# A change to a kernel

A Trainium2 kernel in raw Bass. Each change is traced through the code before it is run; then its result is given, and at the end why.

## The inputs

From the reference program:

~~~python
kernel_name = 'mk_rec_standalone_d1_rec_r8_c4a14f'
~~~

The reference program's inputs, by name, type and shape:

~~~text
r_edge_index: int32 [2, 125000]
r_cate_features: int32 [5, 125000]
L0_rec_cont_features: float32 [8, 125000]
L0_rec_node_emb: float32 [62500, 64]
L0_rec_cate_table: float32 [1250, 64]
L0_rec_Wc: float32 [320, 64]
L0_rec_bc: float32 [64]
L0_rec_ln1_g: float32 [64]
L0_rec_ln1_b: float32 [64]
L0_rec_bn_g: float32 [8]
L0_rec_bn_b: float32 [8]
L0_rec_Wq: float32 [8, 64]
L0_rec_bq: float32 [64]
L0_rec_ln2_g: float32 [64]
L0_rec_ln2_b: float32 [64]
L0_rec_Wm: float32 [128, 64]
L0_rec_bm: float32 [64]
L0_rec_ln3_g: float32 [64]
L0_rec_ln3_b: float32 [64]
L0_rec_Wf: float32 [192, 1]
L0_rec_bf: float32 [1]
~~~

## The kernel

This version passes the check below. Parts that the changes do not touch are left out, as marked.

~~~python
import concourse.bass as bass
from concourse import mybir
from contextlib import ExitStack
import numpy as np
N = 62500
D = 64
E = 125000
OFF = 1250
CATE = 5
CONT = 8
LAYERS = 3
EPS = 1e-5
P = 125
COLS = E // P
HI = N // P
HALF = COLS // 2
TOP = 8
ROUND = 2 * TOP
ROUNDS_MAX = -(-HALF // TOP)
RS = 12
LISTW = (ROUNDS_MAX + 1) * ROUND
FILL_SRC = -float(2 ** 25)
FILL_DST = -float(2 ** 25) + 65534.0
SB = 1000
TILES = SB // P
NSB = E // SB
BLK = 500
NB = SB // BLK
KT = OFF // P
NKT = CATE * KT
RING = 10
GR = 4
TB = BLK // P
PRIME = 1
GSTEP = 10
XROWS = 6 * CONT
XPARTS = ((0, 0), (0, 1), (0, 2), (1, 0), (1, 1), (2, 0))
F_MAX = 13
def rec_kernel(nc, src_e, dst_e, cate, cont, node_emb, tableT, Wc, bc, ln1_g, ln1_b, bn_g, bn_b,
               Wq6, partmask, bq, ln2_g, ln2_b, Wm, bm, ln3_g, ln3_b, Wf, bf, y):
    f32, bf16, f16, i32 = mybir.dt.float32, mybir.dt.bfloat16, mybir.dt.float16, mybir.dt.int32
    ALU, ACT, AX = mybir.AluOpType, mybir.ActivationFunctionType, mybir.AxisListType
    RMAX = bass.bass_isa.ReduceOp.max
    ds = bass.ds
    ctx = ExitStack()
    with ctx:
        def sb(name, shape, dt=f32):
            return ctx.enter_context(nc.sbuf_tensor(name, shape, dt))
        def sem(name):
            return ctx.enter_context(nc.semaphore(name))
        cate16_d = nc.dram_tensor("cate16_d", [NSB, CATE * SB], f16, kind="Internal").ap()
        cxp_d = [nc.dram_tensor(f"cxp{k}_d", [NSB, CONT * SB], bf16, kind="Internal").ap() for k in range(3)]
        u_d = [nc.dram_tensor(f"u{l}_d", [N, 4], f32, kind="Internal").ap() for l in range(LAYERS)]
        out_d = nc.dram_tensor("out_d", [N, 2], f32, kind="Internal").ap()
        yd_d = nc.dram_tensor("yd_d", [E, 1], f32, kind="Internal").ap()
        def views(area):
            at = [0]
            def take(shape, dt=f32):
                words = int(np.prod(shape[1:])) * (2 if dt in (f16, bf16) else 4) // 4
                v = area[0:shape[0], at[0]:at[0] + words]
                at[0] += words
                assert at[0] <= area.shape[1], (at[0], area.shape)
                if dt != f32:
                    v = v.bitcast(dt)
                if len(shape) > 2:
                    names = "abcd"[:len(shape) - 1]
                    v = v.rearrange(f"p ({' '.join(names)}) -> p {' '.join(names)}", **dict(zip(names, shape[1:])))
                return v
            return take
        wide = sb("wide", [128, 15500])
        take = views(wide)
        cont_f = take([P, CONT, SB])
        cate_i = take([P, CATE * SB], i32)
        cate_h = take([P, CATE * SB], f16)
        take = views(wide)
        take([P, CONT * SB])
        cont_part = take([P, CONT, SB], bf16)
        take = views(wide)
        tabT = take([D, OFF])
        Tf = take([P, KT, CATE, D])
        take = views(wide)
        onehot = [take([P, SB], f16) for _ in range(RING)]
        cate_b = [take([P, CATE, SB], f16) for _ in range(2)]
        lo_part = [take([D, BLK]) for _ in range(NB)]
        SD = [take([128, BLK]) for _ in range(NB)]
        R = [take([128, BLK]) for _ in range(NB)]
        cx = [take([XROWS, SB], bf16) for _ in range(2)]
        listmem = sb("listmem", [P, 5 * LISTW])
        take = views(listmem)
        col_key = take([P, 2, HALF])
        valid = take([P, COLS], i32)
        dst_f = take([P, COLS])
        packed = views(listmem)([P, 5, LISTW], i32)
        CH = 20
        NCH = HI // CH
        nodemem = sb("nodemem", [P, 2 * CH * D])
        take = views(nodemem)
        nchunk = [take([P, CH, D]) for _ in range(2)]
# ... lines 99 to 142 left out
        bstat = sb("bstat", [P, 4, CONT])
        sqj = sb("sqj", [P, SB])
        bnp = sb("bnp", [P, 2, CONT])
        onesm = sb("onesm", [P, P])
        pidx_i = sb("pidx_i", [P, 1], i32)
        pidx = sb("pidx", [P, 1])
        wc = sb("wc", [D, CATE, D])
        wsum = sb("wsum", [128, 8])
        T16 = sb("T16", [P, KT, CATE, 2 * D], f16)
        bcb = sb("bcb", [P, D])
        tmax = sb("tmax", [128, 2])
        sc_i = sb("sc_i", [128, 2], i32)
# ... lines 155 to 159 left out
        bqr = sb("bqr", [1, D])
        one1 = sb("one1", [1, 1])
        bqc = sb("bqc", [128, 1])
# ... lines 163 to 173 left out
        X = [[sb(f"X{q}{b}", [128, BLK]) for b in range(NB)] for q in range(2)]
        SQ = [sb(f"SQ{b}", [128, BLK]) for b in range(NB)]
        ZB = [sb(f"ZB{b}", [P, TB, D + 1]) for b in range(NB)]
        ZQ = [sb(f"ZQ{b}", [P, TB, D]) for b in range(NB)]
        var3 = sb("var3", [P, COLS])
        num3 = sb("num3", [P, COLS])
        bank = [ctx.enter_context(nc.psum_tensor(f"bank{k}", [128, 512], f32)) for k in range(8)]
        psA = [[bank[2 * q + b] for b in range(NB)] for q in range(2)]
        acc = [bank[4], bank[5]]
        psCV, psZ = bank[6], bank[7]
        psT, psX, psO, psS = [bank[0], bank[1]], [bank[2], bank[3]], [bank[4], bank[5]], bank[6]
        s_ends, s_cate, s_cont, s_par, s_tabT = sem("ends_loaded"), sem("cate_loaded"), sem("cont_loaded"), sem("params_loaded"), sem("tabT_loaded")
        s_w4 = sem("w4_loaded")
        s_nch = [sem(f"nodes_loaded{k}") for k in range(2)]
        s_iota, s_dve, s_id = sem("iotas_ready"), sem("dve_chain"), sem("ident_ready")
        s_xt, s_xs, s_xo = sem("nodes_transposed"), sem("nodesT_copied"), sem("nodes_projected")
        s_cmax, s_call, s_nr = sem("counts_ready"), sem("counts_reduced"), sem("rounds_ready")
        s_cateh, s_cxp, s_store = sem("cate16_ready"), sem("features_part_ready"), sem("scratch_stored")
        s_bs, s_bt, s_bsq, s_sqs, s_bv = sem("bn_sums"), sem("bn_totals"), sem("bn_centred"), sem("bn_squares"), sem("bn_sqrt")
        s_wc, s_tps, s_tev = sem("wc_ready"), sem("T_product"), sem("T_copied")
        s_tmax, s_tall, s_bqp, s_bqd = sem("tmax_ready"), sem("tmax_reduced"), sem("bq_ready"), sem("bq_column")
# ... lines 195 to 210 left out
        s_sslot, s_sg, s_sout = sem("src_slots_ready"), [sem("s_gathered0"), sem("s_gathered1")], sem("ys_copied")
        s_own = {e: sem(f"carries_waits_{e}") for e in ("dve", "pool", "sp", "pe")}
        t_cate = [sem(f"t_cate_loaded{q}") for q in range(2)]
        t_cx = [sem(f"t_cx_loaded{q}") for q in range(2)]
# ... lines 215 to 224 left out
        BACK = TOP + PRIME
        block = ctx.enter_context(nc.Block())
        def rows(v, n, parts):
            return v.rearrange("(o c) -> o c", o=1).broadcast_to([parts, n])
        NPAR = 17
        PASS_SB = RS + 2
        TAIL = 1 + len(passes) * PASS_SB
        def schedule(eng, body, between):
            body(0, 0, 0, prev=False)
            for n in range(len(passes)):
                i0 = 1 + n * PASS_SB
                with eng.Fori(0, RS // 2) as it:
                    body(2 * it + i0, 1, it + i0 // 2, graph=(n, 2 * it))
                    body(2 * it + (i0 + 1), 0, it + (i0 + 1) // 2, graph=(n, 2 * it + 1))
                between(n)
                body(i0 + RS, 1, (i0 + RS) // 2, nodes=n)
                body(i0 + RS + 1, 0, (i0 + RS + 1) // 2)
            with eng.Fori(0, (NSB - TAIL - 2) // 2) as it:
                body(2 * it + TAIL, 1, it + TAIL // 2)
                body(2 * it + (TAIL + 1), 0, it + (TAIL + 1) // 2)
            body(NSB - 2, 1, (NSB - 2) // 2)
            body(NSB - 1, 0, (NSB - 1) // 2, last=True)
        @block.sync
        def _(sp):
            sp.dma_start(cate_i, cate).then_inc(s_cate, 16)
            sp.dma_start(cont_f, cont.rearrange("s (c k) -> s c k", c=CONT)).then_inc(s_cont, 16)
            def par(dst, src):
                sp.dma_start(dst, src).then_inc(s_par, 16)
            par(wc[:, :, :], Wc.rearrange("d (c k) -> d c k", c=CATE))
            par(bcb[:, :], rows(bc, D, P))
            par(bnp[:, 0, :], rows(bn_g, CONT, P))
            par(bnp[:, 1, :], rows(bn_b, CONT, P))
            par(wq6[:, :], Wq6)
            par(pmask[:, :], partmask)
            par(bqr[:, :], rows(bq, D, 1))
            for k, (g, b) in enumerate(((ln1_g, ln1_b), (ln2_g, ln2_b))):
                par(g12[D * k:D * k + D, :], g.rearrange("(c o) -> c o", o=1))
                par(b12[D * k:D * k + D, :], b.rearrange("(c o) -> c o", o=1))
            par(wm[:, 0:D], Wm)
            for k, v in enumerate((ln3_g, ln3_b, Wf[2 * D:3 * D], bm)):
                par(v3[:, k, :], rows(v, D, 128))
            par(bfb[:, :], rows(bf, 1, P))
            sp.wait_ge(s_cateh, 1)
            sp.dma_start(cate16_d, cate_h).then_inc(s_store, 16)
            for k in range(3):
                sp.wait_ge(s_cxp, k + 1)
                sp.dma_start(cxp_d[k].rearrange("s (c k) -> s c k", c=CONT), cont_part).then_inc(s_store, 16)
            sp.wait_ge(s_store, 64)
            sp.dma_start(tabT, tableT).then_inc(s_tabT, 16)
            def load(i, q):
                sp.dma_start(cate_b[q],
                             cate16_d[ds(i, 1), :].broadcast_to([P, CATE * SB]).rearrange("p (c k) -> p c k", c=CATE)).then_inc(t_cate[q], 16)
                for g, (a, _) in enumerate(XPARTS):
                    sp.dma_start(cx[q][g * CONT:(g + 1) * CONT, :],
                                 cxp_d[a][ds(i, 1), :].rearrange("o (c k) -> (o c) k", c=CONT)).then_inc(t_cx[q], 16)
            sp.wait_ge(s_prep, 1)
            load(0, 0)
            load(1, 1)
            def body(i, q, u, prev=True, graph=None, nodes=None, last=False):
                if not prev or last:
                    return
                sp.wait_ge(t_oh, i * NKT)
                sp.sem_inc(s_own["sp"], 1)
                sp.wait_ge(t_C, i * NB)
                sp.sem_inc(s_own["sp"], 1)
                load(i + 1, 1 - q)
            schedule(sp, body, lambda n: None)
            sp.wait_ge(s_y, 1)
            sp.dma_start(y, ys[:, :]).then_inc(s_out, 16)
            sp.wait_ge(s_out, 16)
        @block.gpsimd
        def _(pool):
            G = nc.gpsimd
# ... lines 298 to 301 left out
            pool.wait_ge(s_id, 1)
            G.affine_select(out=ident[:, :], in_=ident[:, :], compare_op=ALU.not_equal, fill=1.0, base=0,
                            pattern=[[-1, P]], channel_multiplier=1).then_inc(s_id, 1)
            pool.wait_ge(s_cmax, 1)
            G.partition_all_reduce(call[:, :], cmax[:, :], P, RMAX).then_inc(s_call, 1)
            pool.wait_ge(s_tmax, 1)
            G.partition_all_reduce(tmax[:, 1:2], tmax[:, 0:1], 128, RMAX).then_inc(s_tall, 1)
            pool.wait_ge(s_nr, 1)
            rounds = pool.value_load(nround[0:1, 1:2], min_val=RS, max_val=ROUNDS_MAX)
            def gather(out, table, index, done):
                G.indirect_dma_start(out=out, out_offset=None, in_=table,
                                     in_offset=bass.IndirectOffsetOnAxis(index, 0)).then_inc(done, 16)
            for l in range(LAYERS):
                k = passes[l + 1]
                pool.wait_ge(s_umax, l + 1)
                G.partition_all_reduce(umax[:, 1:2], umax[:, 0:1], P, RMAX).then_inc(s_uall, 1)
                pool.wait_ge(s_utab, l + 1)
                pool.dma_start(u_d[l].rearrange("(p h) k -> p h k", p=P), utab).then_inc(s_ust, 16)
# ... lines 320 to 331 left out
            pool.wait_ge(s_outst, 16)
            pool.dma_start(dlast[:, :], out_d[N - 1:N, 1:2].broadcast_to([P, 1])).then_inc(s_dl, 16)
            G.memset(yd[:, :], 0.0).then_inc(s_ydf, 1)
            pool.wait_ge(s_dl, 16)
# ... lines 336 to 372 left out
            def src_out(c, q):
                pool.wait_ge(s_sg[q], (c - q) * (8 * GSTEP))
                pool.sem_inc(s_own["pool"], 1)
                G.tensor_copy(ys[:, ds((c - 2) * GSTEP, GSTEP)], gs[q][:, :, 0]).then_inc(s_sout, 1)
                pool.wait_ge(s_sout, c - 1)
                pool.sem_inc(s_own["pool"], 1)
            NSTEP = COLS // GSTEP
# ... lines 380 to 386 left out
        @block.tensor
        def _(pe):
            mm = nc.tensor.matmul
            for k in range(2):
                pe.wait_ge(s_bs, k + 1)
                mm(psS[0:P, 8 * k:8 * k + CONT], lhsT=onesm[:, :], rhs=bstat[:, k, :], start=True, stop=True).then_inc(s_bt, 1)
            pe.wait_ge(s_id, 2)
            pe.wait_ge(s_w4, 65)
            groups = [(c, g) for c in range(NCH) for g in range(0, CH // 2, 4)]
            def project(m):
                c, g = groups[m]
                npair = min(4, CH // 2 - g)
                pe.wait_ge(s_xs, m + 1)
                for t in range(npair):
                    hi2 = c * CH + 2 * (g + t)
                    o = psO[hi2 * 2 // 500]
                    last = mm(o[0:P, hi2 * 2 % 500:hi2 * 2 % 500 + 4], lhsT=xT[m % 2][:, t * P:(t + 1) * P], rhs=w4[:, :],
                              start=True, stop=True, skip_group_check=True)
                last.then_inc(s_xo, 1)
            for m, (c, g) in enumerate(groups):
                if g == 0:
                    pe.wait_ge(s_nch[c % 2], 16 * (c // 2 + 1))
                if m >= 2:
                    pe.wait_ge(s_xs, m - 1)
                for t in range(min(4, CH // 2 - g)):
                    last = nc.tensor.transpose(psX[m % 2][0:128, t * P:(t + 1) * P],
                                               nchunk[c % 2][:, 2 * (g + t):2 * (g + t) + 2, :].rearrange("p h d -> p (h d)"), ident[:, :])
                last.then_inc(s_xt, 1)
                if m:
                    project(m - 1)
            project(len(groups) - 1)
            pe.wait_ge(s_bqp, 1)
            mm(psS[D:2 * D, 16:17], lhsT=bqr[:, :], rhs=one1[:, :], start=True, stop=True).then_inc(s_bqd, 1)
            pe.wait_ge(s_wc, 1)
            pe.wait_ge(s_tabT, 16)
            for j in range(KT):
                if j >= 2:
                    pe.wait_ge(s_tev, j - 1)
                mm(psT[j % 2][0:P, 0:CATE * D], lhsT=tabT[:, j * P:(j + 1) * P], rhs=wc[:, :, :].rearrange("d c k -> d (c k)"),
                   start=True, stop=True).then_inc(s_tps, 1)
            pe.wait_ge(s_ready, 1)
            pe.wait_ge(s_nr, 1)
            rounds = pe.value_load(nround[0:1, 0:1], min_val=1, max_val=ROUNDS_MAX)
            pe.wait_ge(s_prep, 1)
            def zero_product(c, start):
                return mm(acc[c][0:P, 0:HI], lhsT=zero_l[:, :], rhs=iota16[:, :], start=start, stop=not start,
                          skip_group_check=True)
            def pass_start(n):
                if n:
                    pe.wait_ge(s_accz, n)
                for c in range(2):
                    zero_product(c, True)
# ... lines 439 to 450 left out
            def feature_product(i, q, u, b, prev):
# ... lines 452 to 458 left out
                mm(psCV[D:2 * D, 0:BLK], lhsT=wqx[:, :], rhs=cx[q][:, b * BLK:(b + 1) * BLK],
                   start=True, stop=True).then_inc(t_C, 1)
            def variances(i, b):
                pe.wait_ge(t_sq, i * NB + (b + 1))
                if b == 0:
                    pe.wait_ge(t_Cfree, i * NB + (NB + PRIME))
                else:
                    pe.wait_ge(t_ln, i * NB + (b + PRIME))
                mm(psCV[:, 0:BLK], lhsT=blockones[:, :], rhs=SQ[b][:, :], start=True, stop=True).then_inc(t_V, 1)
            def last_product(i, b):
                pe.wait_ge(t_R, i * NB + (b + 1 + PRIME))
# ... lines 470 to 473 left out
                last.then_inc(t_Z, 1)
            def body(i, q, u, prev=True, graph=None, nodes=None, last=False):
                if not prev:
                    pass_start(0)
                for kt in range(NKT):
                    c, j = kt // KT, kt % KT
                    pe.wait_ge(t_oh, i * NKT + (kt + 1))
                    for b in range(NB):
                        if kt == 0:
                            pe.wait_ge(t_Afree, i * NB + (b + 1))
                        ins = mm(psA[q][b][:, 0:BLK], lhsT=T16[:, j, c, :], rhs=onehot[kt % RING][:, b * BLK:(b + 1) * BLK],
                                 start=kt == 0, stop=kt == NKT - 1)
                        if kt == NKT - 1 and b == 0:
                            ins.then_inc(t_A, 1)
                    ins.then_inc(t_ohfree, 1)
                    if graph and kt % 3 == 2:
                        graph_tile(graph[0], graph[1], kt // 3)
                    if prev and kt in (6, 12):
                        variances(i - 1, int(kt == 12))
                    if kt in (18, 31):
                        feature_product(i, q, u, int(kt == 31), prev)
                    if prev and kt in (25, 34):
                        last_product(i - 1, int(kt == 34))
            def between(n):
                with pe.If(rounds > RS):
                    with pe.Fori(RS, rounds) as r:
                        for t in range(ROUND):
                            graph_tile(n, r, t)
                for c in range(2):
                    ins = zero_product(c, False)
                ins.then_inc(s_pass, 1)
                if n + 1 < len(passes):
                    pass_start(n + 1)
# ... lines 507 to 512 left out
        def _(act):
            A = nc.scalar.activation
            act.dma_start(ends[:, 0, :], src_e).then_inc(s_ends, 16)
            act.dma_start(ends[:, 1, :], dst_e).then_inc(s_ends, 16)
            act.wait_ge(s_w4, 1)
            for k in range(2):
                for c in range(2):
                    act.dma_start(w4[D * k:D * k + D, 2 * k + c:2 * k + c + 1],
                                  Wf[c * D:(c + 1) * D].rearrange("(d o) -> d o", o=1)).then_inc(s_w4, 16)
            for c in range(2):
                act.dma_start(nchunk[c], node_emb[:, c * CH * D:(c + 1) * CH * D].rearrange("p (c d) -> p c d", d=D)).then_inc(s_nch[c], 16)
            for c in range(CONT):
                act.wait_ge(s_bsq, c + 1)
                if c:
                    act.wait_ge(s_sqs, c)
                A(sqj[:, :], cont_f[:, c, :], ACT.Square, accum_out=bstat[:, 1, c:c + 1]).then_inc(s_sqs, 1)
            act.wait_ge(s_bv, 1)
            A(bstat[:, 3, :], bstat[:, 2, :], ACT.Sqrt).then_inc(s_bv, 1)
            per = -(-(CH // 2) // 4)
            for m in range(NCH * per):
                c, g = m // per, m % per
                w = min(4, CH // 2 - 4 * g) * P
                act.wait_ge(s_xt, m + 1)
                if m >= 2:
                    act.wait_ge(s_xo, m - 1)
                A(xT[m % 2][:, 0:w], psX[m % 2][:, 0:w], ACT.Copy).then_inc(s_xs, 1)
                if g == per - 1 and c + 2 < NCH:
                    act.dma_start(nchunk[c % 2], node_emb[:, (c + 2) * CH * D:(c + 3) * CH * D].rearrange("p (c d) -> p c d", d=D)).then_inc(s_nch[c % 2], 16)
            act.wait_ge(s_nr, 1)
            rounds = act.value_load(nround[0:1, 0:1], min_val=1, max_val=ROUNDS_MAX)
            act.wait_ge(s_prep, 1)
            def feature_evac(i, q, b, prev=True):
                act.wait_ge(t_C, i * NB + (b + 1))
                if prev:
                    act.wait_ge(t_xn, (i - 1) * NB + PRIME)
                A(X[q][b][D:2 * D, :], psCV[D:2 * D, 0:BLK], ACT.Identity, bias=bqc[D:2 * D, :]).then_inc(t_Cfree, 1)
            def lo_copy(i, q, b):
                if b == 0:
                    act.wait_ge(t_A, i + 1)
                else:
                    act.wait_ge(t_ohfree, i * NKT + (NKT + RING))
                act.wait_ge(t_x, i * NB + PRIME)
                A(lo_part[b], psA[q][b][D:2 * D, 0:BLK], ACT.Copy, scale=sc_i[0:D, 0:1].bitcast(f32)).then_inc(t_lo, 1)
            def square(i, q, b):
                act.wait_ge(t_x, i * NB + (b + 1 + PRIME))
                act.wait_ge(t_Cfree, i * NB + (b + 1 + PRIME))
                act.wait_ge(t_V, i * NB + PRIME)
                A(SQ[b][:, :], X[q][b][:, :], ACT.Square).then_inc(t_sq, 1)
            def rstd(i, b):
                act.wait_ge(t_V, i * NB + (b + 1 + PRIME))
                act.wait_ge(t_R, i * NB + PRIME)
                A(SD[b], psCV[:, 0:BLK], ACT.Ln, bias=eps[:, :]).then_inc(t_ln, 1)
                act.wait_ge(t_ln, i * NB + (b + 1 + PRIME))
                A(SD[b], SD[b], ACT.Exp, scale=-0.5).then_inc(t_sd, 1)
            def relu(i, b):
                act.wait_ge(t_xn, i * NB + (b + 1 + PRIME))
                act.wait_ge(t_Z, i * NB + PRIME)
                A(R[b], SD[b], ACT.Relu, scale=g12[:, :], bias=b12[:, :]).then_inc(t_R, 1)
            def last_square(i, b):
                act.wait_ge(t_zb, i * NB + (b + 1 + PRIME))
                act.wait_ge(t_red, i * NB + PRIME)
                A(ZQ[b][:, :, :], ZB[b][:, :, 0:D], ACT.Square).then_inc(t_zq, 1)
            def graph_tile(n, r, t):
                k = passes[n]
# ... lines 577 to 583 left out
                ins.then_inc(s_lo[k], 1)
            def body(i, q, u, prev=True, graph=None, nodes=None, last=False):
                if not prev:
                    feature_evac(i, q, 0, False)
                    feature_evac(i, q, 1, False)
                    return
                order = {0: lambda: lo_copy(i - 1, 1 - q, 0), 1: lambda: lo_copy(i - 1, 1 - q, 1),
                         2: lambda: square(i - 1, 1 - q, 0), 4: lambda: square(i - 1, 1 - q, 1),
                         8: lambda: rstd(i - 1, 0), 14: lambda: rstd(i - 1, 1),
                         19: lambda: feature_evac(i, q, 0), 21: lambda: relu(i - 1, 0), 28: lambda: relu(i - 1, 1),
                         32: lambda: feature_evac(i, q, 1), 40: lambda: last_square(i - 1, 0), 46: lambda: last_square(i - 1, 1)}
                for kt in range(NKT):
                    if kt in order:
                        order[kt]()
                    if graph and graph[0] and kt % 3 == 2 and kt < 3 * ROUND:
                        graph_tile(graph[0], graph[1], kt // 3)
                    if nodes == 0 and kt == 8:
                        act.wait_ge(s_degm, 1)
                        A(degm[:, :], degm[:, :], ACT.Sqrt).then_inc(s_degs, 1)
            def between(n):
                if n:
                    with act.If(rounds > RS):
                        with act.Fori(RS, rounds) as r:
                            for t in range(ROUND):
                                graph_tile(n, r, t)
# ... lines 609 to 619 left out
        def _(dve):
            V = nc.vector
            chain = [0]
            def link(ins):
                chain[0] += 1
                ins.then_inc(s_dve, 1)
                dve.wait_ge(s_dve, chain[0])
            V.memset(w4[:, :], 0.0).then_inc(s_w4, 1)
            V.memset(onesm[:, :], 1.0)
            for x in primed:
                dve.sem_inc(x, PRIME)
            dve.sem_inc(t_ohfree, RING)
            dve.sem_inc(t_Afree, 2 * NB)
            for k in passes:
                dve.sem_inc(s_ohu[k], GR)
                dve.sem_inc(s_hi[k], PRIME)
            for k in passes[1:]:
                dve.sem_inc(s_lo[k], BACK)
            dve.wait_ge(s_cate, 16)
            V.tensor_copy(cate_h, cate_i).then_inc(s_cateh, 1)
            dve.wait_ge(s_cont, 16)
            V.tensor_reduce(bstat[:, 0, :], cont_f, AX.X, ALU.add).then_inc(s_bs, 1)
            dve.wait_ge(s_bt, 1)
            link(V.tensor_scalar(bstat[:, 0, :], psS[0:P, 0:CONT], 1.0 / E, None, ALU.mult))
            for c in range(CONT):
                V.tensor_scalar(cont_f[:, c, :], cont_f[:, c, :], bstat[:, 0, c:c + 1], None, ALU.subtract).then_inc(s_bsq, 1)
            dve.wait_ge(s_iota, 3)
            V.tensor_copy(pidx[:, :], pidx_i[:, :])
# ... lines 648 to 655 left out
            link(V.tensor_reduce(cnt[:, :], valid.rearrange("p (h c) -> p h c", h=2), AX.X, ALU.add))
            V.tensor_reduce(cmax[:, :], cnt[:, :], AX.X, ALU.max).then_inc(s_cmax, 1)
            flat = "p h c -> p (h c)"
            V.memset(keys[:, 0, :, :], FILL_SRC)
# ... lines 660 to 665 left out
            dve.wait_ge(s_call, 1)
            link(V.tensor_scalar(nround[:, 2:3], call[:, :], float(TOP - 1), float(TOP), ALU.add, ALU.max))
            link(V.tensor_scalar(nround[:, 0:1], nround[:, 2:3], 3, None, ALU.arith_shift_right))
            V.tensor_scalar(nround[:, 1:2], nround[:, 0:1], float(RS), None, ALU.max).then_inc(s_nr, 1)
            dve.wait_ge(s_nr, 1)
            rounds = dve.value_load(nround[0:1, 0:1], min_val=1, max_val=ROUNDS_MAX)
            dve.wait_ge(s_sqs, CONT)
            dve.sem_inc(s_bs, 1)
            dve.wait_ge(s_bt, 2)
            V.tensor_scalar(bstat[:, 2, :], psS[0:P, 8:8 + CONT], 1.0 / E, EPS, ALU.mult, ALU.add).then_inc(s_bv, 1)
            dve.wait_ge(s_bv, 2)
            link(V.reciprocal(bstat[:, 3, :], bstat[:, 3, :]))
            dve.wait_ge(s_par, 16 * NPAR)
            link(V.tensor_tensor(bnp[:, 0, :], bnp[:, 0, :], bstat[:, 3, :], ALU.mult))
            for c in range(CONT):
                ins = V.tensor_scalar(cont_f[:, c, :], cont_f[:, c, :], bnp[:, 0, c:c + 1], bnp[:, 1, c:c + 1], ALU.mult, ALU.add)
            link(ins)
            link(V.tensor_copy(cont_part, cont_f))
            dve.sem_inc(s_cxp, 1)
            def centre(w, parts, n):
                m = wsum[0:parts, 0:1]
                link(V.tensor_reduce(m, w, AX.X, ALU.add))
                link(V.tensor_scalar(m, m, 1.0 / n, None, ALU.mult))
                link(V.tensor_scalar(w, w, m, None, ALU.subtract))
            m5 = wsum[0:D, 0:CATE]
            link(V.tensor_reduce(m5, wc[:, :, :], AX.X, ALU.add))
            link(V.tensor_scalar(m5, m5, 1.0 / D, None, ALU.mult))
            link(V.tensor_tensor(wc[:, :, :], wc[:, :, :],
                                 m5.rearrange("p (c o) -> p c o", o=1).broadcast_to([D, CATE, D]), ALU.subtract))
            dve.sem_inc(s_wc, 1)
            V.memset(one1[:, :], 1.0)
            centre(bqr[:, :], 1, D)
            dve.sem_inc(s_bqp, 1)
            link(V.tensor_tensor(cont_f, cont_f, cont_part, ALU.subtract))
            dve.wait_ge(s_store, 32)
            link(V.tensor_copy(cont_part, cont_f))
            dve.sem_inc(s_cxp, 1)
            centre(bcb[:, :], P, D)
            centre(wm[:, 0:D], 128, D)
            centre(wq6[:, :], XROWS, D)
            link(V.tensor_copy(wqp[:, 0, :], wq6[:, :]))
            link(V.tensor_tensor(wq6[:, :], wq6[:, :], wqp[:, 0, :], ALU.subtract))
            link(V.tensor_copy(wqp[:, 1, :], wq6[:, :]))
            link(V.tensor_tensor(wqp[:, 2, :], wq6[:, :], wqp[:, 1, :], ALU.subtract))
            link(V.tensor_scalar(wqr[:, :], wqp[:, 0, :], pmask[:, 0:1], None, ALU.mult))
            link(V.scalar_tensor_tensor(wqr[:, :], wqp[:, 1, :], pmask[:, 1:2], wqr[:, :], ALU.mult, ALU.add))
# ... lines 712 to 716 left out
            link(V.tensor_tensor(cont_f, cont_f, cont_part, ALU.subtract))
            dve.wait_ge(s_store, 48)
            link(V.tensor_copy(cont_part, cont_f))
            dve.sem_inc(s_cxp, 1)
# ... lines 721 to 724 left out
            centre(brow[:, 0:D], P, D)
            link(V.tensor_tensor(wtmp[0:P, :], brow[:, 0:D], gw[0:P, :], ALU.mult))
            link(V.tensor_reduce(brow[:, D:D + 1], wtmp[0:P, :], AX.X, ALU.add))
            link(V.tensor_tensor(wtmp[0:P, :], v3[0:P, 1, :], v3[0:P, 2, :], ALU.mult))
            link(V.tensor_reduce(k0[:, 0:1], wtmp[0:P, :], AX.X, ALU.add))
            link(V.tensor_tensor(k0[:, 1:2], k0[:, 0:1], bfb[:, :], ALU.add))
            dve.wait_ge(s_bqd, 1)
            V.tensor_copy(bqc[D:2 * D, :], psS[D:2 * D, 16:17])
            def power_scale(bits, top):
                link(V.tensor_scalar(bits[:, 0:1], top.bitcast(i32), 0x7F800000, None, ALU.bitwise_and))
                link(V.tensor_scalar(bits[:, 0:1], bits[:, 0:1], -float(F_MAX * 2 ** 23), float(2 ** 23), ALU.add, ALU.max))
                link(V.tensor_scalar(bits[:, 1:2], bits[:, 0:1], -1.0, 254.0 * 2 ** 23, ALU.mult, ALU.add))
            link(V.memset(tmax[:, :], 0.0))
            for j in range(KT):
                dve.wait_ge(s_tps, j + 1)
                V.tensor_copy(Tf[:, j, :, :], psT[j % 2][0:P, 0:CATE * D].rearrange("p (c d) -> p c d", c=CATE)).then_inc(s_tev, 1)
            dve.wait_ge(s_tev, KT)
            link(V.memset(Tf[0:1, 0, :, :], 0.0))
            link(V.tensor_tensor(Tf[:, :, 0, :], Tf[:, :, 0, :],
                                 bcb[:, :].rearrange("p (o d) -> p o d", o=1).broadcast_to([P, KT, D]), ALU.add))
            V.tensor_reduce(tmax[0:P, 0:1], Tf, AX.XYZ, ALU.max, apply_absolute_value=True).then_inc(s_tmax, 1)
            dve.wait_ge(s_xo, NCH * -(-(CH // 2) // 4))
            for c in range(2):
                link(V.tensor_copy(xnode[:, :, c * (HI // 2):(c + 1) * (HI // 2)],
                                   psO[c][0:P, 0:HI].rearrange("p (h a) -> p a h", a=2)))
            dve.wait_ge(s_tall, 1)
            power_scale(sc_i, tmax[:, 1:2])
            Tv = Tf.rearrange("p j c d -> p (j c) d")
            T16v = T16[:, :, :, :].rearrange("p j c d -> p (j c) d")
            link(V.tensor_scalar(Tv, Tv, sc_i[0:P, 1:2].bitcast(f32), None, ALU.mult))
            link(V.tensor_copy(T16v[:, :, 0:D], Tv))
            link(V.tensor_tensor(T16v[:, :, D:2 * D], Tv, T16v[:, :, 0:D], ALU.subtract))
            dve.wait_ge(s_store, 64)
            dve.sem_inc(s_prep, 1)
            PACK_STEPS = 22
            MAGIC = 1.5 * 2 ** 23
            def pack_round(r):
                n = [0]
                def done(ins):
                    n[0] += 1
                    ins.then_inc(s_ext, 1)
                def wait():
                    dve.wait_ge(s_ext, r * PACK_STEPS + (n[0] + PRIME))
                def step(ins):
                    done(ins)
                    wait()
# ... lines 771 to 818 left out
            def node_steps(n):
# ... lines 820 to 822 left out
                def first():
                    dve.wait_ge(s_pass, n + 1)
                    if n == 0:
                        V.tensor_scalar(degm[:, :], acc[0][0:P, 0:HI], 1.0, None, ALU.max).then_inc(s_degm, 1)
                        V.tensor_scalar(dis[:, :], acc[0][0:P, 0:HI], 0.0, None, ALU.is_gt).then_inc(s_accz, 1)
                    else:
# ... lines 829 to 838 left out
                    def inverse():
                        dve.wait_ge(s_degs, 1)
                        link(V.reciprocal(degm[:, :], degm[:, :]))
# ... lines 842 to 846 left out
                if n < LAYERS:
                    add(lambda: link(V.tensor_tensor(un[:, :, :], src[:, :, :], both(dis), ALU.mult)))
                    add(lambda: V.tensor_reduce(umax[:, 0:1], un[:, :, :], AX.XY, ALU.max, apply_absolute_value=True).then_inc(s_umax, 1))
                    for _ in range(8):
                        add(lambda: None)
                    def scale():
                        dve.wait_ge(s_uall, n + 1)
                        power_scale(us_i, umax[:, 1:2])
                        if n:
                            dve.wait_ge(s_ust, 16 * n)
# ... lines 857 to 864 left out
                    def out():
                        dve.wait_ge(s_ust, 16 * LAYERS)
                        V.tensor_copy(otab.rearrange("p h a -> p a h"), outn[:, :, :]).then_inc(s_outt, 1)
                    add(out)
                return steps
            def shift(q, count):
                dve.wait_ge(t_cate[q], count)
                V.tensor_scalar(cate_b[q], cate_b[q], pidx[:, 0:1], None, ALU.subtract).then_inc(t_cm, 1)
            def add_parts(i, q, b):
                dve.wait_ge(t_lo, i * NB + (b + 1))
                V.scalar_tensor_tensor(X[q][b][0:D, :], psA[q][b][0:D, 0:BLK], sc_i[0:D, 0:1].bitcast(f32),
                                       lo_part[b], ALU.mult, ALU.add).then_inc(t_x, 1)
            def free_bank(i, b):
                dve.wait_ge(t_x, i * NB + (b + 1 + PRIME))
                dve.sem_inc(t_Afree, 1)
            def normalise(i, q, b):
                dve.wait_ge(t_sd, i * NB + (b + 1 + PRIME))
                V.tensor_tensor(SD[b], X[q][b][:, :], SD[b], ALU.mult).then_inc(t_xn, 1)
            def last_bias(i, b):
                dve.wait_ge(t_Z, i * NB + (b + 1 + PRIME))
                dve.wait_ge(t_zq, i * NB + PRIME)
                V.tensor_tensor(ZB[b][:, :, :], psZ[0:P, 0:TB * (D + 1)].rearrange("p (t d) -> p t d", t=TB),
                                brow[:, :].rearrange("p (o d) -> p o d", o=1).broadcast_to([P, TB, D + 1]), ALU.add).then_inc(t_zb, 1)
            def last_numerator(i, b):
                dve.wait_ge(t_zb, i * NB + (b + 1 + PRIME))
                V.tensor_copy(num3[:, ds(i * TILES + b * TB, TB)], ZB[b][:, :, D])
            def last_variance(i, b):
                dve.wait_ge(t_zq, i * NB + (b + 1 + PRIME))
                V.tensor_reduce(var3[:, ds(i * TILES + b * TB, TB)], ZQ[b][:, :, :], AX.X, ALU.add).then_inc(t_red, 1)
            def body(i, q, u, prev=True, graph=None, nodes=None, last=False):
                if not prev:
                    shift(0, 16)
                if graph and graph[0] == 0:
                    pack_round(graph[1])
                order = {}
                if prev:
                    j, p = i - 1, 1 - q
                    order = {1: lambda: add_parts(j, p, 0), 2: lambda: free_bank(j, 0), 3: lambda: add_parts(j, p, 1),
                             4: lambda: free_bank(j, 1),
                             18: lambda: normalise(j, p, 0), 23: lambda: normalise(j, p, 1),
                             35: lambda: last_bias(j, 0), 36: lambda: last_numerator(j, 0),
                             43: lambda: last_bias(j, 1), 44: lambda: last_numerator(j, 1),
                             45: lambda: last_variance(j, 0), 49: lambda: last_variance(j, 1)}
                steps = node_steps(nodes) if nodes is not None else []
                dve.wait_ge(t_cm, i + 1)
                for kt in range(NKT):
                    c, jj = kt // KT, kt % KT
                    dve.wait_ge(t_ohfree, i * NKT + (kt + 1))
                    V.tensor_scalar(onehot[kt % RING], cate_b[q][:, c, :], float(P * jj), None, ALU.is_equal).then_inc(t_oh, 1)
                    if kt in order:
                        order[kt]()
                    if graph and kt % 3 == 0 and kt < 3 * ROUND:
                        graph_tile(graph[0], graph[1], kt // 3)
                    if kt >= 5 and kt - 5 < len(steps):
                        steps[kt - 5]()
                    if kt == 40 and not last:
                        shift(1 - q, (u + (2 if q else 1)) * 16)
            def between(n):
                with dve.If(rounds > RS):
                    with dve.Fori(RS, rounds) as r:
                        if n == 0:
                            pack_round(r)
                        for t in range(ROUND):
                            graph_tile(n, r, t)
# ... lines 929 to 942 left out
def kernel(**inputs):
# ... lines 944 to 964 left out
    for name, x in arrays.items():
        args.append(nc.dram_tensor(f"in_{name}", x.shape, _mybir.dt.from_np(x.dtype), kind="ExternalInput").ap())
    args.append(nc.dram_tensor("out_y", (P, COLS), _mybir.dt.float32, kind="ExternalOutput").ap())
# ... lines 968 to 971 left out
~~~

## The check

Each version is built for the chip and then run in the instruction-level simulator with its race detector on. The run must end, and the outputs must be finite and agree with the reference within bounds. A version can fail by a data race, a semaphore race, a deadlock, NaN or inf, wrong values, a read of memory that it has not written, or a refusal by the build. The simulator fills memory that was never written with NaN and refuses most reads of bytes that still belong to an earlier tile.

## Change 1, to the kernel above

~~~diff
--- before.py
+++ after.py
@@ -35,6 +35,7 @@
 GSTEP = 10
 XROWS = 6 * CONT
 XPARTS = ((0, 0), (0, 1), (0, 2), (1, 0), (1, 1), (2, 0))
+BN_CHUNKS = (6, 11)
 F_MAX = 13
 def rec_kernel(nc, src_e, dst_e, cate, cont, node_emb, tableT, Wc, bc, ln1_g, ln1_b, bn_g, bn_b,
                Wq6, partmask, bq, ln2_g, ln2_b, Wm, bm, ln3_g, ln3_b, Wf, bf, y):
@@ -76,9 +77,6 @@
         take([P, CONT * SB])
         cont_part = take([P, CONT, SB], bf16)
         take = views(wide)
-        tabT = take([D, OFF])
-        Tf = take([P, KT, CATE, D])
-        take = views(wide)
         onehot = [take([P, SB], f16) for _ in range(RING)]
         cate_b = [take([P, CATE, SB], f16) for _ in range(2)]
         lo_part = [take([D, BLK]) for _ in range(NB)]
@@ -86,6 +84,9 @@
         R = [take([128, BLK]) for _ in range(NB)]
         cx = [take([XROWS, SB], bf16) for _ in range(2)]
         listmem = sb("listmem", [P, 5 * LISTW])
+        take = views(listmem)
+        tabT = take([D, OFF])
+        Tf = take([P, KT, CATE, D])
         take = views(listmem)
         col_key = take([P, 2, HALF])
         valid = take([P, COLS], i32)
@@ -183,7 +184,7 @@
         psCV, psZ = bank[6], bank[7]
         psT, psX, psO, psS = [bank[0], bank[1]], [bank[2], bank[3]], [bank[4], bank[5]], bank[6]
         s_ends, s_cate, s_cont, s_par, s_tabT = sem("ends_loaded"), sem("cate_loaded"), sem("cont_loaded"), sem("params_loaded"), sem("tabT_loaded")
-        s_w4 = sem("w4_loaded")
+        s_w4, s_first = sem("w4_loaded"), sem("wc_bc_loaded")
         s_nch = [sem(f"nodes_loaded{k}") for k in range(2)]
         s_iota, s_dve, s_id = sem("iotas_ready"), sem("dve_chain"), sem("ident_ready")
         s_xt, s_xs, s_xo = sem("nodes_transposed"), sem("nodesT_copied"), sem("nodes_projected")
@@ -226,7 +227,7 @@
         block = ctx.enter_context(nc.Block())
         def rows(v, n, parts):
             return v.rearrange("(o c) -> o c", o=1).broadcast_to([parts, n])
-        NPAR = 17
+        NPAR = 15
         PASS_SB = RS + 2
         TAIL = 1 + len(passes) * PASS_SB
         def schedule(eng, body, between):
@@ -246,12 +247,13 @@
             body(NSB - 1, 0, (NSB - 1) // 2, last=True)
         @block.sync
         def _(sp):
+            sp.dma_start(wc[:, :, :], Wc.rearrange("d (c k) -> d c k", c=CATE)).then_inc(s_first, 16)
+            sp.dma_start(bcb[:, :], rows(bc, D, P)).then_inc(s_first, 16)
+            sp.dma_start(tabT, tableT).then_inc(s_tabT, 16)
             sp.dma_start(cate_i, cate).then_inc(s_cate, 16)
             sp.dma_start(cont_f, cont.rearrange("s (c k) -> s c k", c=CONT)).then_inc(s_cont, 16)
             def par(dst, src):
                 sp.dma_start(dst, src).then_inc(s_par, 16)
-            par(wc[:, :, :], Wc.rearrange("d (c k) -> d c k", c=CATE))
-            par(bcb[:, :], rows(bc, D, P))
             par(bnp[:, 0, :], rows(bn_g, CONT, P))
             par(bnp[:, 1, :], rows(bn_b, CONT, P))
             par(wq6[:, :], Wq6)
@@ -269,8 +271,6 @@
             for k in range(3):
                 sp.wait_ge(s_cxp, k + 1)
                 sp.dma_start(cxp_d[k].rearrange("s (c k) -> s c k", c=CONT), cont_part).then_inc(s_store, 16)
-            sp.wait_ge(s_store, 64)
-            sp.dma_start(tabT, tableT).then_inc(s_tabT, 16)
             def load(i, q):
                 sp.dma_start(cate_b[q],
                              cate16_d[ds(i, 1), :].broadcast_to([P, CATE * SB]).rearrange("p (c k) -> p c k", c=CATE)).then_inc(t_cate[q], 16)
@@ -302,10 +302,10 @@
             pool.wait_ge(s_id, 1)
             G.affine_select(out=ident[:, :], in_=ident[:, :], compare_op=ALU.not_equal, fill=1.0, base=0,
                             pattern=[[-1, P]], channel_multiplier=1).then_inc(s_id, 1)
+            pool.wait_ge(s_tmax, 1)
+            G.partition_all_reduce(tmax[:, 1:2], tmax[:, 0:1], 128, RMAX).then_inc(s_tall, 1)
             pool.wait_ge(s_cmax, 1)
             G.partition_all_reduce(call[:, :], cmax[:, :], P, RMAX).then_inc(s_call, 1)
-            pool.wait_ge(s_tmax, 1)
-            G.partition_all_reduce(tmax[:, 1:2], tmax[:, 0:1], 128, RMAX).then_inc(s_tall, 1)
             pool.wait_ge(s_nr, 1)
             rounds = pool.value_load(nround[0:1, 1:2], min_val=RS, max_val=ROUNDS_MAX)
             def gather(out, table, index, done):
@@ -387,23 +387,35 @@
         @block.tensor
         def _(pe):
             mm = nc.tensor.matmul
-            for k in range(2):
-                pe.wait_ge(s_bs, k + 1)
-                mm(psS[0:P, 8 * k:8 * k + CONT], lhsT=onesm[:, :], rhs=bstat[:, k, :], start=True, stop=True).then_inc(s_bt, 1)
+            pe.wait_ge(s_wc, 1)
+            pe.wait_ge(s_tabT, 16)
+            for j in range(KT):
+                if j >= 2:
+                    pe.wait_ge(s_tev, j - 1)
+                mm(psT[j % 2][0:P, 0:CATE * D], lhsT=tabT[:, j * P:(j + 1) * P], rhs=wc[:, :, :].rearrange("d c k -> d (c k)"),
+                   start=True, stop=True).then_inc(s_tps, 1)
             pe.wait_ge(s_id, 2)
             pe.wait_ge(s_w4, 65)
             groups = [(c, g) for c in range(NCH) for g in range(0, CH // 2, 4)]
             def project(m):
                 c, g = groups[m]
-                npair = min(4, CH // 2 - g)
                 pe.wait_ge(s_xs, m + 1)
-                for t in range(npair):
+                for t in range(min(4, CH // 2 - g)):
                     hi2 = c * CH + 2 * (g + t)
                     o = psO[hi2 * 2 // 500]
                     last = mm(o[0:P, hi2 * 2 % 500:hi2 * 2 % 500 + 4], lhsT=xT[m % 2][:, t * P:(t + 1) * P], rhs=w4[:, :],
                               start=True, stop=True, skip_group_check=True)
                 last.then_inc(s_xo, 1)
+            def bn_total(k):
+                pe.wait_ge(s_bs, k + 1)
+                mm(psS[0:P, 8 * k:8 * k + CONT], lhsT=onesm[:, :], rhs=bstat[:, k, :], start=True, stop=True).then_inc(s_bt, 1)
             for m, (c, g) in enumerate(groups):
+                if (c, g) == (BN_CHUNKS[0], 0):
+                    bn_total(0)
+                if (c, g) == (BN_CHUNKS[1], 0):
+                    bn_total(1)
+                    pe.wait_ge(s_bqp, 1)
+                    mm(psS[D:2 * D, 16:17], lhsT=bqr[:, :], rhs=one1[:, :], start=True, stop=True).then_inc(s_bqd, 1)
                 if g == 0:
                     pe.wait_ge(s_nch[c % 2], 16 * (c // 2 + 1))
                 if m >= 2:
@@ -415,15 +427,6 @@
                 if m:
                     project(m - 1)
             project(len(groups) - 1)
-            pe.wait_ge(s_bqp, 1)
-            mm(psS[D:2 * D, 16:17], lhsT=bqr[:, :], rhs=one1[:, :], start=True, stop=True).then_inc(s_bqd, 1)
-            pe.wait_ge(s_wc, 1)
-            pe.wait_ge(s_tabT, 16)
-            for j in range(KT):
-                if j >= 2:
-                    pe.wait_ge(s_tev, j - 1)
-                mm(psT[j % 2][0:P, 0:CATE * D], lhsT=tabT[:, j * P:(j + 1) * P], rhs=wc[:, :, :].rearrange("d c k -> d (c k)"),
-                   start=True, stop=True).then_inc(s_tps, 1)
             pe.wait_ge(s_ready, 1)
             pe.wait_ge(s_nr, 1)
             rounds = pe.value_load(nround[0:1, 0:1], min_val=1, max_val=ROUNDS_MAX)
@@ -521,23 +524,26 @@
                                   Wf[c * D:(c + 1) * D].rearrange("(d o) -> d o", o=1)).then_inc(s_w4, 16)
             for c in range(2):
                 act.dma_start(nchunk[c], node_emb[:, c * CH * D:(c + 1) * CH * D].rearrange("p (c d) -> p c d", d=D)).then_inc(s_nch[c], 16)
-            for c in range(CONT):
-                act.wait_ge(s_bsq, c + 1)
-                if c:
-                    act.wait_ge(s_sqs, c)
-                A(sqj[:, :], cont_f[:, c, :], ACT.Square, accum_out=bstat[:, 1, c:c + 1]).then_inc(s_sqs, 1)
-            act.wait_ge(s_bv, 1)
-            A(bstat[:, 3, :], bstat[:, 2, :], ACT.Sqrt).then_inc(s_bv, 1)
             per = -(-(CH // 2) // 4)
             for m in range(NCH * per):
                 c, g = m // per, m % per
                 w = min(4, CH // 2 - 4 * g) * P
+                if (c, g) == (BN_CHUNKS[0] + 1, 0):
+                    for f in range(CONT):
+                        act.wait_ge(s_bsq, f + 1)
+                        if f:
+                            act.wait_ge(s_sqs, f)
+                        A(sqj[:, :], cont_f[:, f, :], ACT.Square, accum_out=bstat[:, 1, f:f + 1]).then_inc(s_sqs, 1)
                 act.wait_ge(s_xt, m + 1)
                 if m >= 2:
                     act.wait_ge(s_xo, m - 1)
                 A(xT[m % 2][:, 0:w], psX[m % 2][:, 0:w], ACT.Copy).then_inc(s_xs, 1)
                 if g == per - 1 and c + 2 < NCH:
                     act.dma_start(nchunk[c % 2], node_emb[:, (c + 2) * CH * D:(c + 3) * CH * D].rearrange("p (c d) -> p c d", d=D)).then_inc(s_nch[c % 2], 16)
+                if (c, g) == (BN_CHUNKS[1], per - 1):
+                    act.wait_ge(s_bv, 1)
+                    A(bstat[:, 3, :], bstat[:, 2, :], ACT.Sqrt).then_inc(s_bv, 1)
+            nc.scalar.preload_act_table_set("natural_log_exp_and_others")
             act.wait_ge(s_nr, 1)
             rounds = act.value_load(nround[0:1, 0:1], min_val=1, max_val=ROUNDS_MAX)
             act.wait_ge(s_prep, 1)
@@ -600,6 +606,7 @@
                     if nodes == 0 and kt == 8:
                         act.wait_ge(s_degm, 1)
                         A(degm[:, :], degm[:, :], ACT.Sqrt).then_inc(s_degs, 1)
+                        nc.scalar.preload_act_table_set("natural_log_exp_and_others")
             def between(n):
                 if n:
                     with act.If(rounds > RS):
@@ -635,8 +642,41 @@
                 dve.sem_inc(s_hi[k], PRIME)
             for k in passes[1:]:
                 dve.sem_inc(s_lo[k], BACK)
+            def centre(w, parts, n):
+                m = wsum[0:parts, 0:1]
+                link(V.tensor_reduce(m, w, AX.X, ALU.add))
+                link(V.tensor_scalar(m, m, 1.0 / n, None, ALU.mult))
+                link(V.tensor_scalar(w, w, m, None, ALU.subtract))
+            def power_scale(bits, top):
+                link(V.tensor_scalar(bits[:, 0:1], top.bitcast(i32), 0x7F800000, None, ALU.bitwise_and))
+                link(V.tensor_scalar(bits[:, 0:1], bits[:, 0:1], -float(F_MAX * 2 ** 23), float(2 ** 23), ALU.add, ALU.max))
+                link(V.tensor_scalar(bits[:, 1:2], bits[:, 0:1], -1.0, 254.0 * 2 ** 23, ALU.mult, ALU.add))
+            dve.wait_ge(s_first, 32)
+            m5 = wsum[0:D, 0:CATE]
+            link(V.tensor_reduce(m5, wc[:, :, :], AX.X, ALU.add))
+            link(V.tensor_scalar(m5, m5, 1.0 / D, None, ALU.mult))
+            link(V.tensor_tensor(wc[:, :, :], wc[:, :, :],
+                                 m5.rearrange("p (c o) -> p c o", o=1).broadcast_to([D, CATE, D]), ALU.subtract))
+            dve.sem_inc(s_wc, 1)
+            centre(bcb[:, :], P, D)
+            link(V.memset(tmax[:, :], 0.0))
+            for j in range(KT):
+                dve.wait_ge(s_tps, j + 1)
+                V.tensor_copy(Tf[:, j, :, :], psT[j % 2][0:P, 0:CATE * D].rearrange("p (c d) -> p c d", c=CATE)).then_inc(s_tev, 1)
+            dve.wait_ge(s_tev, KT)
+            link(V.memset(Tf[0:1, 0, :, :], 0.0))
+            link(V.tensor_tensor(Tf[:, :, 0, :], Tf[:, :, 0, :],
+                                 bcb[:, :].rearrange("p (o d) -> p o d", o=1).broadcast_to([P, KT, D]), ALU.add))
+            V.tensor_reduce(tmax[0:P, 0:1], Tf, AX.XYZ, ALU.max, apply_absolute_value=True).then_inc(s_tmax, 1)
             dve.wait_ge(s_cate, 16)
             V.tensor_copy(cate_h, cate_i).then_inc(s_cateh, 1)
+            dve.wait_ge(s_tall, 1)
+            power_scale(sc_i, tmax[:, 1:2])
+            Tv = Tf.rearrange("p j c d -> p (j c) d")
+            T16v = T16[:, :, :, :].rearrange("p j c d -> p (j c) d")
+            link(V.tensor_scalar(Tv, Tv, sc_i[0:P, 1:2].bitcast(f32), None, ALU.mult))
+            link(V.tensor_copy(T16v[:, :, 0:D], Tv))
+            link(V.tensor_tensor(T16v[:, :, D:2 * D], Tv, T16v[:, :, 0:D], ALU.subtract))
             dve.wait_ge(s_cont, 16)
             V.tensor_reduce(bstat[:, 0, :], cont_f, AX.X, ALU.add).then_inc(s_bs, 1)
             dve.wait_ge(s_bt, 1)
@@ -669,38 +709,26 @@
             V.tensor_scalar(nround[:, 1:2], nround[:, 0:1], float(RS), None, ALU.max).then_inc(s_nr, 1)
             dve.wait_ge(s_nr, 1)
             rounds = dve.value_load(nround[0:1, 0:1], min_val=1, max_val=ROUNDS_MAX)
+            dve.wait_ge(s_par, 16 * NPAR)
+            V.memset(one1[:, :], 1.0)
+            centre(bqr[:, :], 1, D)
+            dve.sem_inc(s_bqp, 1)
             dve.wait_ge(s_sqs, CONT)
             dve.sem_inc(s_bs, 1)
             dve.wait_ge(s_bt, 2)
             V.tensor_scalar(bstat[:, 2, :], psS[0:P, 8:8 + CONT], 1.0 / E, EPS, ALU.mult, ALU.add).then_inc(s_bv, 1)
             dve.wait_ge(s_bv, 2)
             link(V.reciprocal(bstat[:, 3, :], bstat[:, 3, :]))
-            dve.wait_ge(s_par, 16 * NPAR)
             link(V.tensor_tensor(bnp[:, 0, :], bnp[:, 0, :], bstat[:, 3, :], ALU.mult))
             for c in range(CONT):
                 ins = V.tensor_scalar(cont_f[:, c, :], cont_f[:, c, :], bnp[:, 0, c:c + 1], bnp[:, 1, c:c + 1], ALU.mult, ALU.add)
             link(ins)
             link(V.tensor_copy(cont_part, cont_f))
             dve.sem_inc(s_cxp, 1)
-            def centre(w, parts, n):
-                m = wsum[0:parts, 0:1]
-                link(V.tensor_reduce(m, w, AX.X, ALU.add))
-                link(V.tensor_scalar(m, m, 1.0 / n, None, ALU.mult))
-                link(V.tensor_scalar(w, w, m, None, ALU.subtract))
-            m5 = wsum[0:D, 0:CATE]
-            link(V.tensor_reduce(m5, wc[:, :, :], AX.X, ALU.add))
-            link(V.tensor_scalar(m5, m5, 1.0 / D, None, ALU.mult))
-            link(V.tensor_tensor(wc[:, :, :], wc[:, :, :],
-                                 m5.rearrange("p (c o) -> p c o", o=1).broadcast_to([D, CATE, D]), ALU.subtract))
-            dve.sem_inc(s_wc, 1)
-            V.memset(one1[:, :], 1.0)
-            centre(bqr[:, :], 1, D)
-            dve.sem_inc(s_bqp, 1)
             link(V.tensor_tensor(cont_f, cont_f, cont_part, ALU.subtract))
             dve.wait_ge(s_store, 32)
             link(V.tensor_copy(cont_part, cont_f))
             dve.sem_inc(s_cxp, 1)
-            centre(bcb[:, :], P, D)
             centre(wm[:, 0:D], 128, D)
             centre(wq6[:, :], XROWS, D)
             link(V.tensor_copy(wqp[:, 0, :], wq6[:, :]))
@@ -730,30 +758,10 @@
             link(V.tensor_tensor(k0[:, 1:2], k0[:, 0:1], bfb[:, :], ALU.add))
             dve.wait_ge(s_bqd, 1)
             V.tensor_copy(bqc[D:2 * D, :], psS[D:2 * D, 16:17])
-            def power_scale(bits, top):
-                link(V.tensor_scalar(bits[:, 0:1], top.bitcast(i32), 0x7F800000, None, ALU.bitwise_and))
-                link(V.tensor_scalar(bits[:, 0:1], bits[:, 0:1], -float(F_MAX * 2 ** 23), float(2 ** 23), ALU.add, ALU.max))
-                link(V.tensor_scalar(bits[:, 1:2], bits[:, 0:1], -1.0, 254.0 * 2 ** 23, ALU.mult, ALU.add))
-            link(V.memset(tmax[:, :], 0.0))
-            for j in range(KT):
-                dve.wait_ge(s_tps, j + 1)
-                V.tensor_copy(Tf[:, j, :, :], psT[j % 2][0:P, 0:CATE * D].rearrange("p (c d) -> p c d", c=CATE)).then_inc(s_tev, 1)
-            dve.wait_ge(s_tev, KT)
-            link(V.memset(Tf[0:1, 0, :, :], 0.0))
-            link(V.tensor_tensor(Tf[:, :, 0, :], Tf[:, :, 0, :],
-                                 bcb[:, :].rearrange("p (o d) -> p o d", o=1).broadcast_to([P, KT, D]), ALU.add))
-            V.tensor_reduce(tmax[0:P, 0:1], Tf, AX.XYZ, ALU.max, apply_absolute_value=True).then_inc(s_tmax, 1)
             dve.wait_ge(s_xo, NCH * -(-(CH // 2) // 4))
             for c in range(2):
                 link(V.tensor_copy(xnode[:, :, c * (HI // 2):(c + 1) * (HI // 2)],
                                    psO[c][0:P, 0:HI].rearrange("p (h a) -> p a h", a=2)))
-            dve.wait_ge(s_tall, 1)
-            power_scale(sc_i, tmax[:, 1:2])
-            Tv = Tf.rearrange("p j c d -> p (j c) d")
-            T16v = T16[:, :, :, :].rearrange("p j c d -> p (j c) d")
-            link(V.tensor_scalar(Tv, Tv, sc_i[0:P, 1:2].bitcast(f32), None, ALU.mult))
-            link(V.tensor_copy(T16v[:, :, 0:D], Tv))
-            link(V.tensor_tensor(T16v[:, :, D:2 * D], Tv, T16v[:, :, 0:D], ALU.subtract))
             dve.wait_ge(s_store, 64)
             dve.sem_inc(s_prep, 1)
             PACK_STEPS = 22
~~~

### Trace

1. The diff, in order:
- `BN_CHUNKS = (6, 11)` is added.
- `tabT` and `Tf` move from `wide` to `listmem`, under `col_key`, `valid` and `dst_f`.
- `s_first` is added, and `NPAR` goes from 17 to 15.
- SP loads `wc`, `bcb` and `tabT` first; the wait on `s_store` 64 before `tabT` goes.
- Pool swaps its two all-reduces.
- PE does the T products first. `bn_total(0)` goes to chunk 6; `bn_total(1)` and the `bqr` product go to chunk 11.
- ACT does its squares before chunk 7 and its Sqrt after chunk 11, and two table preloads are added.
- DVE moves the `wc`, `Tf`, `tmax` and `T16` work to the front, and centres `bqr` before the wait on `s_sqs`.

2. Space. `ROUNDS_MAX` = 63, so `LISTW` = 64*16 = 1024 and `listmem` has 5120 words. `tabT` takes 1250 and `Tf` 10*5*64 = 3200, 4450 in all. The `take` assertion holds and no new area is allocated.

3. Parameter counts. The remaining `par` calls are bnp 2, wq6, pmask and bqr 3, ln1/ln2 4, wm 1, v3 4, bfb 1: 15, equal to `NPAR`. `s_first` gets 2*16 and DVE waits for the full 32. `wc` and `bcb` have landed before their first read.

4. Do DVE's own writes to `listmem` catch `Tf` alive? PE reads `tabT` ten times; DVE waits for `s_tps` up to 10 before the last copy. The last reader of `Tf` is `link(V.tensor_tensor(T16v[:, :, D:2 * D], ...))`, and the link holds DVE until it completes. The `valid` work comes later on DVE. These writers are ordered.

5. Is there another early writer of `listmem`? `tabT` now loads at kernel start into words 0..1249 of partitions 0..63, and `col_key` owns words 0..999. Pool's `s_iota` producers are in lines 298 to 301, left out; DVE waits for three. Whether one of them fills `col_key` is not shown. If one did, it would be unordered with the `tabT` load. This stays an open risk and is not the basis of the verdict.

6. T product ring: j = 0 and 1 use banks 0 and 1 freely. j = 2 waits `s_tev` 1, and j = 9 waits `s_tev` 8, which is the copy of j = 7 in the same bank. DVE copies only after `s_tps` j+1. Transposes use banks 2 and 3 and projections banks 4 and 5, so there is no bank meeting here.

7. Deadlock around Pool: it waits `s_tmax` first. DVE reaches that increment after `s_first` and the T products, with no dependence on `s_call`. DVE reaches `s_cmax` after `s_tall`, which Pool gives. The swap agrees with DVE's order.

8. Deadlock around the BN chunks: `per` = 3.
- PE at m = 18 waits `s_bs` 1; DVE gives it after `s_cont`.
- ACT at m = 21 waits `s_bsq` 1..8; DVE gives these after `s_bt` 1, which PE gave at m = 18.
- PE at m = 33 waits `s_bs` 2. DVE gives that after `s_nr`, `s_par` and `s_sqs` 8, none of which needs PE past chunk 7.
- ACT's Sqrt follows m = 35 and needs `s_xt` 36; PE reaches it after `bn_total(1)`, since ACT has freed the earlier groups.
- DVE waits `s_bv` 2 meanwhile, and nobody up to there needs DVE.

The chain runs.

9. `wsum` and `tmax`: every `centre` step is linked, so reuse of `wsum[:, 0:1]` is ordered. `tmax` is cleared through a link before its reduce, and Pool reads after `s_tmax`. `sc_i` is written after `s_tall`. `Tf` row 0 is cleared only after `s_tev` 10. These values keep their order.

10. Bank 6, `psS`, has three products. `bn_total(0)` writes partitions 0..124, columns 0..7. DVE reads them after `s_bt` 1 through a link, and `bn_total(1)` waits for `s_bs` 2, which DVE gives far later. This pair is closed.

11. Next pair in the same bank. PE now runs, with nothing between but a wait:
`mm(psS[0:P, 8 * k:8 * k + CONT], ...).then_inc(s_bt, 1)` with k = 1, then `pe.wait_ge(s_bqp, 1)`, then `mm(psS[D:2 * D, 16:17], lhsT=bqr[:, :], ...)`.
On DVE: `dve.sem_inc(s_bqp, 1)`, `dve.wait_ge(s_sqs, CONT)`, `dve.sem_inc(s_bs, 1)`, `dve.wait_ge(s_bt, 2)`, and then the read `V.tensor_scalar(bstat[:, 2, :], psS[0:P, 8:8 + CONT], ...)`.
Is the third product ordered with that read? `s_bqp` is 1 before `s_bs` becomes 2, so PE's wait on it is already met when `bn_total(1)` issues. The `bqr` product follows at once. DVE starts its read when `s_bt` reaches 2, on completion of `bn_total(1)`. No semaphore goes from that read to the `bqr` product, or from the product to the read: `s_bqd` is waited on only much later.

12. Do the places meet? Read: bank 6, partitions 0..124, columns 8..15. Write: bank 6, partitions 64..127, column 16. The bytes differ, but quadrants 2 and 3 of the bank are shared. The Trainium skill's PSUM page says a TensorE write and a VectorE read on one bank and quadrant at once collide even at disjoint columns, raise `PSUM_COLLISION`, and can spoil the read; it asks for guards by bank and quadrant. In the earlier text, `s_bqp` came after the linked reciprocal and hence after this read (the reciprocal needs `s_bv` 2, ACT's Sqrt after that read's increment). Moving `centre(bqr)` ahead removed that order.

13. Remaining places. `one1` is written before `centre`'s links, so PE sees it. `bqc` reads after `s_bqd` 1. ACT's squares share `sqj` under `s_sqs`, and `cont_f` is not rescaled until `s_bv` 2. The preloads touch tables only; Sqrt comes before the first preload, and the second follows the degree Sqrt. The builder's handling of that call is not shown. The loads into `wide` stay behind `s_prep` and `s_store` 64.

14. Weighing. The waits admit no deadlock, and the arithmetic is kept. The `bqr` product on bank 6 has no order with DVE's read of `psS[0:P, 8:16]`, and the two follow the same `s_bt` event, so they are close in time. The `col_key` overlap, if a hidden iota writes it, would also be a race. The forecast is a data race, as a bank conflict in PSUM; the doubt is whether the detector judges disjoint columns of a bank.

Verdict before the run: it fails with a data race (chance of passing: 17 in 100).

### Result

The version failed with a data race.

~~~text
PsumBankConflict: PSUM bank conflict (core 0): DVE READ(bank6) and the earlier PE WRITE(bank6) both use PSUM bank 6, partitions 64-95, and nothing orders them: the earlier instruction is PE instruction #231 and engine DVE is only synchronized with PE instructions through #230.
Prior Instruction I-1583 :  PE Matmult wait:S[bq_ready]>=1 out=[dt.float32@bank6_set+32784:[[512, 64], [1, 1]]] in=[dt.float32@one1_set:[[1, 1], [1, 1]], dt.float32@bqr_set:[[64, 1], [1, 64]]] start_tensor_calc=True stop_tensor_calc=True tile_size=(32, 64) tile_position=(0, 64)  update:S[bq_column]++1
Current Instruction I-11268 : DVE TensorScalarPtr wait:S[bn_totals]>=2 out=[dt.float32@bstat_set+16:[[32, 125], [1, 8]]] in=[dt.float32@bank6_set+8:[[512, 125], [1, 8]], 0.000008, 0.00001] op0=AluOpType.mult reverse0=False op1=AluOpType.add reverse1=False apply_transpose=False is_tensor_scalar_addr=False is_scalar_tensor_tensor=False is_tensor_tensor_scan=False negate_second_output=False  update:S[bn_sqrt]++1
~~~

## Trying a fix

Steps 11 and 12: PE #231 is the `bqr` product, whose `s_bqp` wait predates `bn_total(1)`, #230. DVE's `psS` read waits only for `s_bt` 2. PE must also wait for `s_bv` 1, the read's completion; delaying `s_bqp` past `s_bv` 2 would deadlock with ACT's Sqrt.

~~~diff
--- before.py
+++ after.py
@@ -416,4 +416,5 @@
                     bn_total(1)
                     pe.wait_ge(s_bqp, 1)
+                    pe.wait_ge(s_bv, 1)
                     mm(psS[D:2 * D, 16:17], lhsT=bqr[:, :], rhs=one1[:, :], start=True, stop=True).then_inc(s_bqd, 1)
                 if g == 0:
~~~

The first `s_bv` increment comes when DVE's read completes, so the product follows it. That read needs only `bn_total(1)`, already issued, so no cycle forms. ACT raises `s_bv` to 2 only after waiting for 1, so the new wait is safe against that increment. The main risk is the hidden iota writer over `tabT`; the run reached the BN read without reporting it, though a later fault may still show. Chance of passing: 84 in 100.

The patched version passed the check.

The run confirms the cure under the check; the patched version was not run on a chip. The added wait supplies the one missing order, and PE gives up overlapping the `bqr` product, and the chunk 11 transposes behind it, with DVE's read.

The cause says "whose `s_bqp` wait predates `bn_total(1)`". In the code that wait follows `bn_total(1)`; the increment it needs comes earlier. The "hidden iota writer" that the fix names as its main risk is a guess at left-out lines.

## Why change 1 failed

The deciding rule, in the message and the Trainium skill's PSUM page, is that two engines on one bank and quadrant must be ordered, even at disjoint columns. In the passing kernel `centre(bqr)` and its `s_bqp` followed DVE's read through `s_bv` 2 and the linked reciprocal.

A chip can be harmed: where the accesses overlap in time, the skill page measured `PSUM_COLLISION`, status 1004 and wrong reads. Whether they overlap here was not run.

The trace in hindsight. The forecast was right; steps 11 and 12 decided it.

Step 13 says "The loads into `wide` stay behind `s_prep` and `s_store` 64". That is true of `load(...)` only; the SP loads of `cate_i` and `cont_f`, also in `wide`, have no wait.

Step 5 rested on left-out lines, a possible early writer of `col_key`. The patched version keeps the `listmem` layout and the early `tabT` load, and the check reports no such race there. Step 13's doubt about the preload call is settled for the build, since the patched version keeps it. Step 14's doubt is settled by the message: the checker objects at disjoint columns.

To carry over. When a semaphore increment moves earlier on one engine, list every access that its old place ordered. For PSUM, compare bank and 32-partition quadrant between the released matmul and the other engine's reads, even at disjoint columns.
